# A change to a kernel

A Trainium2 kernel in raw Bass. Each change is traced through the code before it is run; then its result is given, and at the end why.

## The inputs

From the reference program:

~~~python
kernel_name = 'mk_conv_attn_hybrid_d2_conv_nhwc512_r2_d53e91'
~~~

The reference program's inputs, by name, type and shape:

~~~text
x: float32 [4, 32, 32, 256]
L0_conv_W_theta: float32 [256, 32]
L0_conv_b_theta: float32 [32]
L0_conv_W_phi: float32 [256, 32]
L0_conv_b_phi: float32 [32]
L0_conv_W_g: float32 [256, 32]
L0_conv_b_g: float32 [32]
L0_conv_W_out: float32 [32, 256]
L0_conv_b_out: float32 [256]
L1_attn_w_qkv: float32 [768, 256]
L1_attn_w_out: float32 [256, 256]
L1_attn_b_out: float32 [256]
L1_ffn_W_gate: float32 [256, 16]
L1_ffn_W1: float32 [16, 256, 512]
L1_ffn_W2: float32 [16, 512, 256]
~~~

## The kernel

This version passes the check below. Parts that the changes do not touch are left out, as marked.

~~~python
from contextlib import ExitStack
import concourse.bass as bass
from concourse import mybir
P = 128
ALU = mybir.AluOpType
ACT = mybir.ActivationFunctionType
AX = mybir.AxisListType
F32 = mybir.dt.float32
BF16 = mybir.dt.bfloat16
I32 = mybir.dt.int32
U32 = mybir.dt.uint32
HEADS = 8
PINV_ITERS = 6
EPS_LN = 1e-5
QUADS = 4
class Chain:
    def __init__(self, sem, per_pass=0):
        self.sem, self.per_pass, self.n = sem, per_pass, 0
    def link(self, eng, ins, i=None):
        self.n += 1
        ins.then_inc(self.sem, 1)
        eng.wait_ge(self.sem, self.n if i is None else i * self.per_pass + self.n)
    def close(self):
        assert self.n == self.per_pass, ("steps of a pass", self.n)
def conv_attn_nystrom_moe_kernel(
    nc, x, w_theta, b_theta, w_phi, b_phi, w_g, b_g, w_out0, b_out0, w_qkv, w_out1, b_out1, w_gate, w1, w2, out,
):
    B, HH, WW, D = x.shape
    N = HH * WW
    T = B * N
    NT = N // P
    TT = T // P
    KC = D // P
    F = w_theta.shape[1]
    HD = D // HEADS
    M = P
    RUN = N // M
    GH = P // HD
    NG = HEADS // GH
    E, _, H = w1.shape
    HC = H // P
    BLOCKS = 2 * T // P + E
    SLOT_ROWS = 2 * T
    HALF = N // 2
# ... lines 45 to 48 left out
    xn2_dram = nc.dram_tensor("xn2_scratch", (T, D), F32, kind="Internal").ap()
    y_dram = nc.dram_tensor("y_scratch", (SLOT_ROWS, D), F32, kind="Internal").ap()
    with ExitStack() as ctx:
        def sb(name, shape, dt=F32):
            return ctx.enter_context(nc.sbuf_tensor(name, shape, dt))
        def sem(name):
            return ctx.enter_context(nc.semaphore(name))
        PS = ctx.enter_context(nc.psum_tensor("PS", [P, 8, 512], F32))
# ... lines 57 to 82 left out
        PT = arena[:, 15360:17408].rearrange("p (b n) -> p b n", b=2)
# ... lines 84 to 88 left out
        RX = arena[:, 23552:25600].rearrange("p (g h r m) -> p g h r m", g=NG, h=GH, r=2)
        AT = arena[:, 26624:27648].rearrange("p (g n) -> p g n", g=NG)
# ... lines 91 to 98 left out
        OT = low[:, 4864:5376].rearrange("p (b n) -> p b n", b=2)
        inv_T = arena[:, 30208:30720].rearrange("p (b d) -> p b d", b=2)
        head_sum = sb("head_sum", [P, 2, HEADS])
        head_inv = sb("head_inv", [P, 2, HEADS])
# ... lines 103 to 109 left out
        BW = BLOCKS + 4
# ... lines 111 to 135 left out
        both = low[:, 1536:1792].bitcast(BF16)
        weighed = low[:, 1536:2560].rearrange("p (t k e) -> p t k e", k=2, e=E)
        probs = low[:, 2560:3072].rearrange("p (t e) -> p t e", e=E)
        ST = 4
# ... lines 140 to 186 left out
        pr_mm = sem("pr_mm")
        pr_used = sem("pr_used")
        lm_ready = sem("lm_ready")
        pinv_mm = sem("pinv_mm")
# ... lines 191 to 195 left out
        inv_ready = sem("inv_ready")
        inv_mm = sem("inv_mm")
        inv_copied = sem("inv_copied")
        y_head_mm = sem("y_head_mm")
        y_head_ready = sem("y_head_ready")
# ... lines 201 to 242 left out
        PIECE_BANK = {n + 1: (7, 1)[n] if n < NG else (1, 6)[n % 2] for n in range(n_pieces)}
        piece_no = {pg: n + 1 for n, pg in enumerate(pieces)}
        BULK = 24
        FIRST = 4
        UNIT_BANK = dict(enumerate([6, 7, 4, 5, 2, 3, 6, 7, 0, 1, 4, 5, 2, 3, 0, 1, 4, 5, 6, 7, 4, 5, 4, 5]))
        UNIT_BANK.update({-4: 4, -3: 5, -2: 6, -1: 7})
        UNIT_PREV = {6: 0, 7: 1, 10: 2, 11: 3, 12: 4, 13: 5, 14: 8, 15: 9, 20: 16, 21: 17, 22: 20, 23: 21}
# ... lines 250 to 252 left out
        UNITS = 3 * NT
        RAW = 13312
        def s_banks(u):
            return 4 if NT <= u < 2 * NT else (4, 6)[u % 2]
        passed = {e: sem(f"passed_{e}") for e in ("pool", "pe", "dve", "sp")}
        def apart(eng, name):
            eng.sem_inc(passed[name], 1)
# ... lines 260 to 279 left out
            def deviation(t, i):
                pool_steps.link(pool, pool.tensor_scalar(aggr[:, t, 2:3], aggr[:, t, 1:2], EPS_LN, None, ALU.add), i)
                return pool.tensor_tensor(aggr[:, t, 3:4], aggr[:, t, 2:3], minus_half[:], ALU.pow)
            def add_bias(j):
                pool.wait_ge(x_loaded, (j + 1) * 16)
                pool.tensor_tensor(xb, xs, bo0.unsqueeze(1).broadcast_to([P, NT, D]), ALU.add).then_inc(xb_ready, 1)
# ... lines 286 to 305 left out
            def gather(n, b):
                pool.tensor_copy(gather_ix[:, b:b + 1], token_of[:, bass.ds(n, 1)]).then_inc(gix, 1)
                pool.wait_ge(gix, n + 1)
                apart(pool, "pool")
                pool.indirect_dma_start(xg[:, b, :], None, xn2_dram,
                                        bass.IndirectOffsetOnAxis(ap=gather_ix[:, b:b + 1], axis=0)).then_inc(xg_loaded[b], 16)
# ... lines 312 to 366 left out
        def transposes(pe, dst_bank, srcs):
            for n, s in enumerate(srcs):
                mm = pe.transpose(PS[0:s.shape[1], dst_bank, n * P:n * P + s.shape[0]], s, ident[0:s.shape[0], 0:s.shape[0]])
            return mm
        @block.tensor
        def _(pe):
# ... lines 373 to 378 left out
            pe.wait_ge(prep_copied, 4)
            pe.wait_ge(weights_loaded, 16 * 13)
            i = 0
            def bulk_free(n):
                if n in UNIT_PREV:
                    last = UNIT_PREV[n]
                    pe.wait_ge(bulk_act if last % 2 else bulk_dve, (act_count if last % 2 else dve_count)(i, last))
            def bulk_done(n):
                pe.wait_ge(bulk_dve, dve_count(i, n))
                pe.wait_ge(bulk_act, act_count(i, n))
            def turn(n, src, half):
                for c in range(KC):
                    bulk_free(n + c)
                    srcs = [src[:, 4 * half + t, c * P:(c + 1) * P] for t in range(4)]
                    transposes(pe, UNIT_BANK[n + c], srcs).then_inc(bulk_mm, 1)
            def project(bank, w, m, half, src):
                for c in range(KC):
                    mm = pe.matmul(PS[0:m, bank, :], w[c], src[:, c, half * 512:half * 512 + 512],
                                   start=c == 0, stop=c == KC - 1)
                return mm
            def project_tpg(half):
                project(6 + half, [w_tpg[:, c, :] for c in range(KC)], 3 * F, half, x0T).then_inc(tpg_mm, 1)
            def turn_g(j):
                pe.wait_ge(tpg_ready, j * 2 + 2)
                apart(pe, "pe")
                for t in range(NT):
                    mm = pe.transpose(PS[:, 0, t * F:(t + 1) * F], gT[0:F, t * P:(t + 1) * P], ident[0:F, 0:F])
                mm.then_inc(gt_mm, 1)
            def scores(u, k):
                b = s_banks(u)
                if k == 0 and u == 2 * NT + 1:
                    pe.wait_ge(pinv_ev, (i + 1) * n_pieces)
                elif k == 0 and NT < u <= 2 * NT:
                    pe.wait_ge(s_exp, i * UNITS + u)
                elif k == 0 and u >= 2:
                    pe.wait_ge(s_exp, i * UNITS + u - 1)
                if u < NT:
                    ops = thT[:, u * P:(u + 1) * P], phT[:, k * 512:(k + 1) * 512]
                elif u < 2 * NT:
                    h = u - NT
                    ops = (ql_bd[:, h // GH, (h % GH) * M:(h % GH + 1) * M],
                           kT[:, h // GH, k * 512:(k + 1) * 512])
                else:
                    t = u - 2 * NT
                    ops = qT[:, k, t * P:(t + 1) * P], kl_bd[:, k, :]
                mm = pe.matmul(PS[:, b + k, :], ops[0], ops[1], start=True, stop=True)
                if k == 1:
                    mm.then_inc(s_mm, 1)
            pe.wait_ge(x_loaded, 16)
            turn(-4, xs, 0)
            turn(-2, xs, 1)
            bulk_done(-1)
            for half in range(2):
                project_tpg(half)
            turn_g(0)
            for k in range(2):
                scores(0, k)
            with pe.Fori(0, B) as i:
                def copied(u):
                    pe.wait_ge(t_act, i * UNITS + u + 1)
                    if u >= 2 * NT:
                        pe.wait_ge(t_dve, i * NT + u - 2 * NT + 1)
                def turn_probs(u, k):
                    if k == 0:
                        pe.wait_ge(s_exp, i * UNITS + u + 1)
                        if u >= 1:
                            copied(u - 1)
                    mm = transposes(pe, 2 + k, [Pm[:, u % 2, (4 * k + n) * P:(4 * k + n + 1) * P] for n in range(4)])
                    if k == 1:
                        mm.then_inc(t_mm, 1)
                def turn_inverses(t):
                    pe.wait_ge(inv_ready, i * NT + t + 1)
                    if t >= 2:
                        pe.wait_ge(ot_ready, i * UNITS + 2 * NT + t - 1)
                    for g in range(NG):
                        for j in range(QUADS):
                            h = g * GH + j
                            mm = pe.matmul(PS[HD * j:HD * j + HD, 0, g * P:(g + 1) * P], head_inv[:, t % 2, h:h + 1].broadcast_to([P, HD]),
                                           ident[:], start=True, stop=True, tile_position=(0, HD * j))
                    mm.then_inc(inv_mm, 1)
                def values(u):
                    copied(u)
                    if u >= 1:
                        pe.wait_ge(ot_ready, i * UNITS + u)
                    if u >= NT and u < 2 * NT and u - NT >= 1:
                        pe.wait_ge(pr_used, i * UNITS + u)
                    if u >= 2 * NT:
                        pe.wait_ge(inv_copied, i * NT + min(u - 2 * NT + 2, NT))
                    pt = lambda n: PT[:, u % 2, n * P:(n + 1) * P]
                    if u < 2 * NT:
                        for r in range(2):
                            for j in range(QUADS):
                                n = 2 * j + r
                                vals = g_sb[:, n, :] if u < NT else v[:, n, (u - NT) * HD:(u - NT + 1) * HD]
                                mm = pe.matmul(PS[HD * j:HD * j + HD, 0, 0:P], vals, pt(n), start=r == 0, stop=r == 1,
                                               tile_position=(0, HD * j))
                    else:
                        for g in range(NG):
                            for j in range(QUADS):
                                mm = pe.matmul(PS[HD * j:HD * j + HD, 0, 256 + g * P:256 + (g + 1) * P], Y_sb[:, g * GH + j, :],
                                               pt(g * GH + j), start=True, stop=True, tile_position=(0, HD * j))
                    mm.then_inc(pv_mm, 1)
                def finish(u):
                    pe.wait_ge(ot_ready, i * UNITS + u + 1)
                    if u >= 1:
                        pe.wait_ge(pr_used, i * UNITS + u)
                    if u < NT:
                        mm = pe.matmul(PS[:, 1, 0:D], OT[:, u % 2, 0:P], wo0_sb, start=True, stop=True)
                    elif u < 2 * NT:
                        mm = pe.matmul(PS[:, 0, 256:256 + HD], OT[:, u % 2, 0:P], stacked_ident[:], start=True, stop=True)
                    else:
                        for c in range(KC):
                            mm = pe.matmul(PS[:, 1, 0:D], OT[:, u % 2, c * P:(c + 1) * P], wT_out1[:, c, :],
                                           start=c == 0, stop=c == KC - 1)
                    mm.then_inc(pr_mm, 1)
                def qk(n, r, half):
                    bulk_free(n)
                    project(UNIT_BANK[n], [wT_qkv[:, c, r * P:(r + 1) * P] for c in range(KC)], P, half, xT).then_inc(bulk_mm, 1)
                for k in range(2):
                    scores(1, k)
                pe.wait_ge(g_ready, i + 1)
                for s in range(NT + 2):
                    for k in range(2):
                        if s < NT:
                            turn_probs(s, k)
                    for k in range(2):
                        if s + 2 < NT:
                            scores(s + 2, k)
                    if 1 <= s <= NT:
                        values(s - 1)
                    if s >= 2:
                        finish(s - 2)
                    if s == NT - 1:
                        pe.wait_ge(xn_ready, i * NT + NT // 2)
                        turn(0, xn, 0)
                    if s == NT:
                        bulk_done(1)
                        for r in range(2):
                            qk(2 + r, r, 0)
                copied(NT - 1)
                for r in range(2, 2 * KC):
                    qk(2 + r, r, 0)
                pe.wait_ge(xn_ready, (i + 1) * NT)
                turn(6, xn, 1)
                bulk_done(7)
                pe.wait_ge(ot_ready, i * UNITS + NT)
                for r in range(2 * KC):
                    qk(8 + r, r, 1)
# ... lines 527 to 529 left out
                        mm = pe.matmul(PS[:, 6, r * M:(r + 1) * M], wT_qkv[:, c, r * P:(r + 1) * P], xm[:, c, :],
                                       start=c == 0, stop=c == KC - 1)
                mm.then_inc(lm_mm, 1)
                def value_rows(n):
                    bulk_free(n)
                    for t2 in range(2):
                        t = 2 * (n - 12) + t2
                        for c in range(KC):
                            mm = pe.matmul(PS[:, UNIT_BANK[n], t2 * D:(t2 + 1) * D], xT[:, c, t * P:(t + 1) * P],
                                           wT_qkv[:, c, 2 * D:3 * D], start=c == 0, stop=c == KC - 1)
                    mm.then_inc(bulk_mm, 1)
                value_rows(12)
                value_rows(13)
                bulk_done(11)
                pe.wait_ge(lm_ready, i + 1)
                for g in range(NG):
                    pe.matmul(PS[:, PIECE_BANK[g + 1], :], q_lm[:, g, :], kl_bd[:, g, :], start=True, stop=True).then_inc(pinv_mm, 1)
                for k in range(2):
                    scores(NT, k)
                value_rows(14)
                pe.wait_ge(pinv_in, i * NG + 2)
                value_rows(15)
                bulk_done(13)
                def inverse_piece(p, g, pair):
                    k = piece_no[(p, g, pair)]
                    pe.wait_ge(pinv_ev, i * n_pieces + k - 2)
                    bank = PS[:, PIECE_BANK[k], :]
                    if p == "transpose":
                        mm = transposes(pe, PIECE_BANK[k], [RX[:, g, h, 1, :] for h in range(GH)])
                    elif p == "norm 1":
                        mm = pe.matmul(bank, ones[:], RX[:, g, :, 1, :], start=True, stop=True)
                    elif p == "norm inf":
                        mm = pe.matmul(bank, ones[:], AT[:, g, :], start=True, stop=True)
                    elif p == "start":
                        for h in range(GH):
                            at = AT[:, g, h * M:(h + 1) * M]
                            mm = pe.matmul(bank[:, h * M:(h + 1) * M], at, at, start=True, stop=True)
                    elif p < PINV_ITERS - 1:
                        for h in (2 * pair, 2 * pair + 1):
                            o = (h % 2) * 2 * M
                            mm = pe.matmul(bank[:, o:o + 2 * M], RX[:, g, h, 0, :], RX[:, g, h].rearrange("p r m -> p (r m)"),
                                           start=True, stop=True)
                    else:
                        for h in range(GH):
                            mm = pe.matmul(bank[:, h * M:(h + 1) * M], RX[:, g, h, 0, :], RX[:, g, h, 1, :], start=True, stop=True)
                    mm.then_inc(pinv_mm, 1)
                for s in range(NT + 1):
                    mine = slot_pieces.get(s, [])
                    if s >= 2:
                        finish(NT + s - 2)
                    for k in range(2):
                        if s < NT:
                            turn_probs(NT + s, k)
                    if s == 0:
                        bulk_done(15)
                    for k in range(2):
                        if s < NT:
                            scores(NT + s + 1, k)
                        for piece in mine[k:k + 1]:
                            inverse_piece(*piece)
                    if 1 <= s <= NT:
                        values(NT + s - 1)
                    for piece in mine[2:]:
                        inverse_piece(*piece)
                def head_values(hs):
                    pe.wait_ge(pr_used, i * UNITS + NT + hs[-1] + 1)
                    for h in hs:
                        mm = pe.matmul(PS[:, 1, h * HD:(h + 1) * HD], RX[:, h // GH, h % GH, 1, :], W_sb[:, h, :],
                                       start=True, stop=True)
                    return mm
                for k in range(2):
                    scores(2 * NT + 1, k)
                head_values(range(HEADS - 2))
                finish(2 * NT - 1)
                for s in range(NT + 2):
                    if s < NT:
                        turn_inverses(s)
                        for k in range(2):
                            turn_probs(2 * NT + s, k)
                    if s == 0:
                        head_values(range(HEADS - 2, HEADS)).then_inc(y_head_mm, 1)
                    for k in range(2):
                        if s + 2 < NT:
                            scores(2 * NT + s + 2, k)
                    if s == 0:
                        pe.wait_ge(y_head_ready, i + 1)
                    if 1 <= s <= NT:
                        values(2 * NT + s - 1)
                    if s >= 2:
                        finish(2 * NT + s - 2)
                    if s == NT - 2:
                        pe.wait_ge(x_loaded, (i + 2) * 16)
                        turn(16, xs, 0)
                    if s == NT - 1:
                        pe.wait_ge(xn2_ready, i * NT + NT // 2)
                        turn(18, xn, 0)
                        turn(20, xs, 1)
                    if s == NT:
                        bulk_done(21)
                        project_tpg(0)
                    if s == NT + 1:
                        project_tpg(1)
                def gate(half):
                    for c in range(KC):
                        mm = pe.matmul(PS[0:E, 2 + half, :], wgate_sb[:, c, :], xT[:, c, half * 512:half * 512 + 512],
                                       start=c == 0, stop=c == KC - 1)
                    mm.then_inc(gate_mm, 1)
                gate(0)
                pe.wait_ge(xn2_ready, (i + 1) * NT)
                turn(22, xn, 1)
                turn_g(i + 1)
                bulk_done(23)
                gate(1)
                for k in range(2):
                    scores(0, k)
                pe.wait_ge(gate_ready, i * 2 + 2)
                apart(pe, "pe")
                for t in range(NT):
                    mm = pe.transpose(PS[:, 1, t * E:(t + 1) * E], gateT[0:E, t * P:(t + 1) * P], ident[0:E, 0:E])
                mm.then_inc(gate_mm, 1)
            pe.wait_ge(hot_ready, 1)
            pe.matmul(PS[:, 0, :], lower_h[:], both, start=True, stop=True)
            pe.matmul(PS[:, 1, :], ones_h[:], both, start=True, stop=True).then_inc(rank_mm, 1)
            def place(s, b, first=False):
                pe.wait_ge(sel_ready, s + 1)
                pe.wait_ge(rows_scaled, s + 1)
                for j in range(2 * ST):
                    mm = pe.matmul(PS[:, 2, 0:2 * BLOCKS], hot_lo[:, b, j, :], hot_val[:, b, :, j, :],
                                   start=first and j == 0, stop=False, skip_group_check=True)
                mm.then_inc(sel_used, 1)
            for b in range(2):
                place(b, b, first=b == 0)
            with pe.Fori(1, TT // ST // 2) as i:
                for b in range(2):
                    place(2 * i + b, b)
            pe.wait_ge(tables_ready, 1)
            def turn_rows(b, r, p, m):
                pe.wait_ge(xg_loaded[b], 16 * (r + 1))
                transposes(pe, p, [xg[:, b, c * P:(c + 1) * P] for c in range(KC)]).then_inc(xt_mm, 1)
            def hidden(n, p, e):
                pe.wait_ge(xgT_ready, n + 1)
                pe.wait_ge(experts_loaded, e * 32 + 32)
                for c in range(KC):
                    mm = pe.matmul(PS[:, 2 + p, :], xgT[:, p, c, :], w1_sb[:, bass.ds(e * (KC * H) + c * H, H)],
                                   start=c == 0, stop=c == KC - 1)
                mm.then_inc(h_mm, 1)
# ... lines 676 to 697 left out
        def _(act):
            act.wait_ge(weights_loaded, 16 * 13)
            i = 0
            def bulk(n, dst, scale=1.0):
                act.wait_ge(bulk_mm, mm_count(i, n))
                act.activation(dst, PS[:, UNIT_BANK[n], :], ACT.Identity, scale=scale).then_inc(bulk_act, 1)
            def tpg_out(j, half):
                act.wait_ge(tpg_mm, j * 2 + half + 1)
                for k, dst in enumerate((thT, phT, gT)):
                    rows = slice(F * k, F * k + F)
                    ins = act.activation(dst[0:F, half * 512:half * 512 + 512], PS[rows, 6 + half, :], ACT.Identity, bias=bias_col[rows, :])
                ins.then_inc(tpg_ready, 1)
# ... lines 710 to 713 left out
            with act.Fori(0, B) as i:
                def exponentials(u):
                    act.wait_ge(s_max, i * UNITS + u + 1)
                    if u >= 2:
                        act.wait_ge(t_mm, i * UNITS + u - 1)
                    src = PS[:, s_banks(u):s_banks(u) + 2, :].rearrange("p b n -> p (b n)")
                    if u < 2 * NT:
                        if u == NT:
                            act.wait_ge(pr_used, i * UNITS + NT)
                        act.activation(Pm[:, u % 2, :], src, ACT.Exp, bias=neg_max[:, u % 2, 0:1],
                                       accum_out=row_sum[:, u % NT:u % NT + 1]).then_inc(s_exp, 1)
                    else:
# ... lines 726 to 729 left out
                        ins.then_inc(s_exp, 1)
                def turned(u):
                    act.wait_ge(t_mm, i * UNITS + u + 1)
                    if u >= 2:
                        act.wait_ge(pv_mm, i * UNITS + u - 1)
                    if u < 2 * NT:
                        act.copy(PT[:, u % 2, :], PS[:, 2:4, :].rearrange("p b n -> p (b n)")).then_inc(t_act, 1)
                    else:
                        act.copy(PT[:, u % 2, 0:512], PS[:, 2, :]).then_inc(t_act, 1)
                exponentials(0)
                for s in range(NT):
                    if s + 1 < NT:
                        exponentials(s + 1)
                    turned(s)
                bulk(1, xT[:, 1, 0:512])
                bulk(3, qT[:, 1, 0:512], scale=HD ** -0.5)
# ... lines 746 to 755 left out
                for s in range(NT):
                    turned(NT + s)
                    exponentials(NT + s + 1)
                for s in range(NT):
                    if s + 1 < NT:
                        exponentials(2 * NT + s + 1)
                    turned(2 * NT + s)
                    if s == NT - 1:
                        bulk(17, x0T[:, 1, 0:512])
# ... lines 765 to 774 left out
            def scale_rows(s, b, again):
                act.wait_ge(hi_ready, s + 1)
                if again:
                    act.wait_ge(sel_used, s - 1)
                for k in range(2):
                    ins = act.activation(hot_val[:, b, 0, k::2, :], hot_hi[:, b, k::2, :], ACT.Copy, scale=row_no[:, k:k + 1])
                ins.then_inc(rows_scaled, 1)
# ... lines 782 to 795 left out
        def _(dve):
# ... lines 797 to 819 left out
            def bulk(n, dst, scale=None):
                dve.wait_ge(bulk_mm, mm_count(i, n))
                src = PS[:, UNIT_BANK[n], :]
                if scale is not None:
                    cp = dve.tensor_scalar(dst, src, scale, None, ALU.mult)
                else:
                    cp = dve.tensor_copy(dst, src)
                cp.then_inc(bulk_dve, 1)
            def maxima(u, pass_no=None):
                dve.wait_ge(s_mm, (i if pass_no is None else pass_no) * UNITS + u + 1)
                if u >= 2:
                    dve.wait_ge(s_exp, i * UNITS + u - 1)
                src = PS[:, s_banks(u):s_banks(u) + 2, :].rearrange("p b n -> p (b n)")
                dst = neg_max[:, u % 2, 0:1]
                if u >= 2 * NT:
                    src, dst = src.rearrange("p (h m) -> p h m", m=M), neg_max[:, u % 2, :]
                dve.tensor_reduce(dst, src, AX.X, ALU.max, negate=True).then_inc(s_max, 1)
            def g_out(j):
                dve.wait_ge(gt_mm, j + 1)
                dve.tensor_copy(misc[:, 0, :], PS[:, 0, 0:NT * F]).then_inc(g_ready, 1)
            bulk(-4, x0T[:, 0, 0:512])
            bulk(-2, x0T[:, 0, 512:1024])
            g_out(0)
            maxima(0)
            with dve.Fori(0, B) as i:
                link = lambda ins: dve_steps.link(dve, ins, i)
                def inverses(t):
                    u = 2 * NT + t
                    dve.wait_ge(s_exp, i * UNITS + u + 1)
                    if t >= 2:
                        dve.wait_ge(inv_mm, i * NT + t - 1)
                    dve.reciprocal(head_inv[:, t % 2, :], head_sum[:, u % 2, :]).then_inc(inv_ready, 1)
                def turned(t):
                    u = 2 * NT + t
                    dve.wait_ge(t_mm, i * UNITS + u + 1)
                    dve.wait_ge(pv_mm, i * UNITS + u - 1)
                    dve.tensor_copy(PT[:, u % 2, 512:1024], PS[:, 3, :]).then_inc(t_dve, 1)
                def out_t(u):
                    dve.wait_ge(pv_mm, i * UNITS + u + 1)
                    if u >= 2:
                        dve.wait_ge(pr_mm, i * UNITS + u - 1)
                    if u < 2 * NT:
                        dve.tensor_copy(OT[:, u % 2, 0:P], PS[:, 0, 0:P]).then_inc(ot_ready, 1)
                    else:
                        dve.wait_ge(inv_copied, i * NT + u - 2 * NT + 1)
                        dve.tensor_tensor(OT[:, u % 2, :], PS[:, 0, 256:512], inv_T[:, u % 2, :], ALU.mult).then_inc(ot_ready, 1)
                def moments(row, t, done):
                    link(dve.bn_stats(stats[:, 0:6], row))
                    apart(dve, "dve")
                    dve.bn_aggr(aggr[:, t, 0:2], stats[:, 0:6]).then_inc(done, 1)
                def norm(row, t):
                    return dve.tensor_scalar(xn[:, t, :], row, aggr[:, t, 0:1], aggr[:, t, 3:4], ALU.subtract, ALU.mult)
                def t2_row(t):
                    return t2_all[:, bass.ds(i * NT + t, 1), :].rearrange("p o d -> p (o d)")
                def norm0(t):
                    dve.wait_ge(dev_ready, i * NT + t + 1)
                    norm(x1[:, t, :], t).then_inc(xn_ready, 1)
                def norm1(t):
                    dve.wait_ge(dev2_ready, i * NT + t + 1)
                    norm(t2_row(t), t).then_inc(xn2_ready, 1)
                def rows0(t):
                    u = t
                    link(dve.reciprocal(row_inv[:, t:t + 1], row_sum[:, t:t + 1]))
                    dve.wait_ge(pr_mm, i * UNITS + u + 1)
                    dve.scalar_tensor_tensor(x1[:, t, :], PS[:, 1, 0:D], row_inv[:, t:t + 1], xb[:, t, :],
                                             ALU.mult, ALU.add).then_inc(pr_used, 1)
                    dve.wait_ge(pr_used, i * UNITS + u + 1)
                    moments(x1[:, t, :], t, x1_done)
                def rows1(t):
                    u = 2 * NT + t
                    dve.wait_ge(pr_mm, i * UNITS + u + 1)
                    dve.wait_ge(x1b_ready, i * NT + t + 1)
                    dve.tensor_tensor(t2_row(t), PS[:, 1, 0:D], x1[:, t, :], ALU.add).then_inc(pr_used, 1)
                    dve.wait_ge(pr_used, i * UNITS + u + 1)
                    apart(dve, "dve")
                    moments(t2_row(t), t, x2_done)
                maxima(1)
                dve.wait_ge(xb_ready, i + 1)
                for s in range(NT + 2):
                    if s + 2 < NT:
                        maxima(s + 2)
                    if 1 <= s <= NT:
                        out_t(s - 1)
                    if s >= 2:
                        rows0(s - 2)
                        if s == 3:
                            dve.wait_ge(xn_free, i + 1)
                        if s >= 3:
                            norm0(s - 3)
                    if s == NT - 1:
                        bulk(0, xT[:, 0, 0:512])
                    if s == NT:
                        bulk(2, qT[:, 0, 0:512], scale=HD ** -0.5)
                bulk(4, kT[:, 0, 0:512])
                norm0(NT - 1)
                bulk(6, xT[:, 0, 512:1024])
                dve.wait_ge(bulk_act, act_count(i, 7))
                dve.wait_ge(bulk_dve, dve_count(i, 6))
                for c in range(KC):
                    ins = dve.tensor_reduce(xm[:, c, :], xT[:, c, :].rearrange("p (m r) -> p m r", r=RUN), AX.X, ALU.add)
                ins.then_inc(xm_ready, 1)
                bulk(8, qT[:, 0, 512:1024], scale=HD ** -0.5)
                bulk(10, kT[:, 0, 512:1024])
                dve.wait_ge(lm_mm, i + 1)
                for j in range(GH):
                    rows = slice(HD * j, HD * j + HD)
                    sums = PS[rows, 6, :].rearrange("p (a g m) -> p a g m", a=2, g=NG)
                    dve.tensor_scalar(ql_bd[rows, :, j * M:(j + 1) * M], sums[:, 0], HD ** -0.5 / RUN, None, ALU.mult)
                    dve.tensor_scalar(kl_bd[rows, :, j * M:(j + 1) * M], sums[:, 1], 1.0 / RUN, None, ALU.mult)
                dve.tensor_scalar(q_lm.rearrange("p g m -> p (g m)"), PS[:, 6, 0:NG * M], HD ** -0.5 / RUN, None, ALU.mult).then_inc(lm_ready, 1)
                scale_c = small[:, 8:16]
                heads = lambda ap: ap.rearrange("p (h m) -> p h m", m=M)
                spread = lambda ap: ap.unsqueeze(2).broadcast_to([P, GH, M])
                for g in range(NG):
                    bank = heads(PS[:, PIECE_BANK[g + 1], :])
                    dve.wait_ge(pinv_mm, i * n_pieces + g + 1)
                    link(dve.tensor_reduce(small[:, 16 + 4 * g:20 + 4 * g], bank, AX.X, ALU.max, negate=True))
                    dve.tensor_tensor(RX[:, g, :, 1, :], bank, spread(small[:, 16 + 4 * g:20 + 4 * g]), ALU.add).then_inc(pinv_in, 1)
                bulk(12, v[:, 0:2, :].rearrange("p t d -> p (t d)"))
                maxima(NT)
                for g in range(NG):
                    dve.wait_ge(pinv_exp, i * NG + g + 1)
                    link(dve.tensor_reduce(small[:, 56 + 4 * g:60 + 4 * g], RX[:, g, :, 1, :], AX.X, ALU.add))
                    link(dve.reciprocal(small[:, 24:28], small[:, 56 + 4 * g:60 + 4 * g]))
                    dve.tensor_tensor(RX[:, g, :, 1, :], RX[:, g, :, 1, :], spread(small[:, 24:28]), ALU.mult).then_inc(pinv_ev, 1)
                    if g == 0:
                        bulk(14, v[:, 4:6, :].rearrange("p t d -> p (t d)"))
                def inverse_piece(p, g, pair):
                    k = piece_no[(p, g, pair)]
                    dve.wait_ge(pinv_mm, i * n_pieces + k)
                    done = lambda ins: ins.then_inc(pinv_ev, 1)
                    A, bank = RX[:, g, :, 1, :], PS[:, PIECE_BANK[k], :]
                    if p == "transpose":
                        done(dve.tensor_copy(AT[:, g, :], bank))
                    elif p == "norm 1":
                        done(dve.tensor_reduce(small[:, 28 + 4 * g:32 + 4 * g], heads(bank), AX.X, ALU.max))
                    elif p == "norm inf":
                        link(dve.tensor_reduce(small[:, 36:40], heads(bank), AX.X, ALU.max))
                        link(dve.tensor_tensor(small[:, 40:44], small[:, 28 + 4 * g:32 + 4 * g], small[:, 36:40], ALU.mult))
                        link(dve.reciprocal(scale_c[:, g * GH:(g + 1) * GH], small[:, 40:44]))
                        done(dve.tensor_scalar(small[:, 48 + 4 * g:52 + 4 * g], scale_c[:, g * GH:(g + 1) * GH], -1.0, None, ALU.mult))
                    elif p == "start":
                        for h in range(GH):
                            ins = dve.scalar_tensor_tensor(RX[:, g, h, 0, :], bank[:, h * M:(h + 1) * M],
                                                           small[:, 48 + 4 * g + h:49 + 4 * g + h], ident[:], ALU.mult, ALU.add)
                        done(ins)
                    elif p < PINV_ITERS - 1:
                        src = bank.rearrange("p (h r m) -> p h r m", r=2, m=M)
                        mine = RX[:, g, 2 * pair:2 * pair + 2]
                        dve.tensor_copy(mine[:, :, 0, :], src[:, :, 0, :])
                        done(dve.tensor_tensor(mine[:, :, 1, :], src[:, :, 1, :], mine[:, :, 1, :], ALU.add))
                    else:
                        done(dve.tensor_tensor(A, heads(bank), A, ALU.add))
                for s in range(NT + 2):
                    if s >= 2:
                        h = s - 2
                        link(dve.reciprocal(row_inv[:, h:h + 1], row_sum[:, h:h + 1]))
                        dve.wait_ge(pr_mm, i * UNITS + NT + h + 1)
                        dve.tensor_scalar(W_sb[:, h, :], PS[:, 0, 256:256 + HD], row_inv[:, h:h + 1], None, ALU.mult).then_inc(pr_used, 1)
                    mine = slot_pieces.get(s, [])
                    for piece in mine[0:1]:
                        inverse_piece(*piece)
                    if s < NT:
                        maxima(NT + s + 1)
                    for piece in mine[1:2]:
                        inverse_piece(*piece)
                    if 1 <= s <= NT:
                        out_t(NT + s - 1)
                    for piece in mine[2:]:
                        inverse_piece(*piece)
                maxima(2 * NT + 1)
                inverses(0)
                for s in range(NT + 2):
                    if s == 0:
                        dve.wait_ge(y_head_mm, i + 1)
                        dve.tensor_tensor(Y_sb, PS[:, 1, 0:D].rearrange("p (h d) -> p h d", d=HD),
                                          scale_c.unsqueeze(2).broadcast_to([P, HEADS, HD]), ALU.mult).then_inc(y_head_ready, 1)
                    if s < NT:
                        dve.wait_ge(inv_mm, i * NT + s + 1)
                        dve.tensor_copy(inv_T[:, s % 2, :], PS[:, 0, 0:D]).then_inc(inv_copied, 1)
                        turned(s)
                    if 1 <= s <= NT:
                        out_t(2 * NT + s - 1)
                    if s + 2 < NT:
                        maxima(2 * NT + s + 2)
                    if s + 1 < NT:
                        inverses(s + 1)
                    if s >= 2:
                        rows1(s - 2)
                        if s >= 3:
                            norm1(s - 3)
                    if s == NT - 1:
                        bulk(16, x0T[:, 0, 0:512])
                    if s == NT:
                        bulk(18, xT[:, 0, 0:512])
                        bulk(20, x0T[:, 0, 512:1024])
                norm1(NT - 1)
                bulk(22, xT[:, 0, 512:1024])
                g_out(i + 1)
                dve.wait_ge(gate_mm, 3 * i + 2)
                dve.tensor_copy(gateT[0:E, 512:1024], PS[0:E, 3, :]).then_inc(gate_ready, 1)
                maxima(0, i + 1)
                dve.wait_ge(gate_mm, 3 * i + 3)
                link(dve.tensor_copy(logits[:, bass.ds(i * NT, NT), :].rearrange("p t e -> p (t e)"), PS[:, 1, 0:NT * E]))
                dve.memset(small[:, 4:5], 0.0).then_inc(sample_done, 1)
                dve_steps.close()
            link = lambda ins: dve_chain2.link(dve, ins)
            spread = lambda ap, n: ap.unsqueeze(2).broadcast_to([ap.shape[0], ap.shape[1], n])
            for t in range(TT):
                ins = dve.max(out=top[:, t, :], in_=logits[:, t, :])
            link(ins)
            dve.tensor_tensor(gates[:], top[:, :, 0:2], spread(top[:, :, 0], 2), ALU.subtract)
            dve.tensor_tensor(probs, logits[:], spread(top[:, :, 0], E), ALU.subtract).then_inc(probs_in, 1)
            for t in range(TT):
                ins = dve.max_index(out=top_i[:, t, :], in_max=top[:, t, :], in_values=logits[:, t, :])
            link(ins)
            link(dve.tensor_copy(pick[:], top_i[:, :, 0:2]))
            link(dve.tensor_tensor(oh.rearrange("p t k e -> p (t k) e"), iota_e[:].unsqueeze(1).broadcast_to([P, 2 * TT, E]),
                                   spread(pick[:].rearrange("p t k -> p (t k)"), E), ALU.is_equal))
            by_t = lambda ap: ap.rearrange("p (t e) -> p t e", e=E)
            dve.tensor_tensor(by_t(both), oh[:, :, 0, :], oh[:, :, 1, :], ALU.add).then_inc(hot_ready, 1)
            dve.wait_ge(probs_exp, 1)
            link(dve.tensor_reduce(prob_sum[:, 0, :], probs, AX.X, ALU.add))
            link(dve.reciprocal(prob_sum[:, 1, :], prob_sum[:, 0, :]))
            dve.tensor_tensor(gates[:], gates[:], spread(prob_sum[:, 1, :], 2), ALU.mult)
            dve.wait_ge(rank_mm, 1)
            by_e = lambda ap: ap.rearrange("p (e t) -> p e t", e=E)
            counts = PS[:, 1, :].rearrange("p (t e) -> p e t", e=E)
            link(dve.tensor_copy(by_e(total), counts))
            link(dve.tensor_tensor_scan(run, total, zero_col[:].broadcast_to([P, TT * E]), 0.0, ALU.add, ALU.add))
            link(dve.tensor_tensor(total, run, total, ALU.subtract))
            first, last = by_e(total)[:, :, 0], by_e(run)[:, :, TT - 1]
            link(dve.tensor_tensor(col_e[:, 0, :], last, first, ALU.subtract))
            link(dve.tensor_scalar(col_ei[:], col_e[:, 0, :], float(P - 1), None, ALU.add))
            link(dve.tensor_scalar(col_ei[:], col_ei[:], 7, 7, ALU.logical_shift_right, ALU.logical_shift_left))
            link(dve.tensor_copy(col_e[:, 1, :], col_ei[:]))
            link(dve.tensor_tensor_scan(col_e[:, 2, :], col_e[:, 1, :], zero_col[:].broadcast_to([P, E]), 0.0, ALU.add, ALU.add))
            link(dve.tensor_tensor(col_e[:, 3, :], col_e[:, 2, :], col_e[:, 1, :], ALU.subtract))
            link(dve.tensor_tensor(col_e[:, 4, :], col_e[:, 3, :], first, ALU.subtract))
            link(dve.tensor_tensor(by_e(total), by_e(total), spread(col_e[:, 4, :], TT), ALU.add))
            link(dve.tensor_tensor(by_t(run), by_t(PS[:, 0, :]), by_e(total).rearrange("p e t -> p t e"), ALU.add))
            link(dve.tensor_tensor(weighed, oh, by_t(run).unsqueeze(2).broadcast_to([P, TT, 2, E]), ALU.mult))
            link(dve.tensor_reduce(pos[:], weighed.rearrange("p t k e -> p (t k) e"), AX.X, ALU.add))
            link(dve.tensor_copy(pos_i[:, 0], pos[:]))
            dve.tensor_scalar(pos_i[:, 1], pos_i[:, 0], P - 1, None, ALU.bitwise_and)
            link(dve.tensor_scalar(pos_i[:, 2], pos_i[:, 0], 7, None, ALU.logical_shift_right))
            dve.tensor_copy(pos_lo[:], pos_i[:, 1])
            link(dve.tensor_copy(pos_hi[:], pos_i[:, 2]))
            def select(s, b, again):
                mine = bass.ds(s * (2 * ST), 2 * ST)
                row_of_all = lambda ap, n: ap[:].unsqueeze(1).broadcast_to([P, 2 * ST, n])
                if again:
                    dve.wait_ge(rows_scaled, s - 1)
                    dve.wait_ge(sel_used, s - 1)
                dve.tensor_tensor(hot_hi[:, b], row_of_all(iota_hi, BLOCKS), spread(pos_hi[:, mine], BLOCKS),
                                  ALU.is_equal).then_inc(hi_ready, 1)
                dve.tensor_tensor(hot_lo[:, b], row_of_all(iota_lo, P), spread(pos_lo[:, mine], P), ALU.is_equal)
                dve.wait_ge(hi_ready, s + 1)
                dve.tensor_tensor(hot_val[:, b, 1], hot_hi[:, b], spread(tile_no[:].rearrange("p t k -> p (t k)")[:, mine], BLOCKS),
                                  ALU.mult).then_inc(sel_ready, 1)
            for b in range(2):
                select(b, b, False)
            with dve.Fori(1, TT // ST // 2) as i:
                for b in range(2):
                    select(2 * i + b, b, True)
            link(dve.tensor_tensor(ended, spread(iota_blk[:], E), col_e[:, 2, :].unsqueeze(1).broadcast_to([P, BW, E]), ALU.is_ge))
            dve.memset(slot[:, 0, :], 0.0)
            link(dve.tensor_reduce(slot[:, 2, :], ended, AX.X, ALU.add))
            dve.tensor_scalar(expert_of[:], slot[:, 2, :], float(E - 1), None, ALU.min)
# ... lines 1089 to 1098 left out
            def rows_turned(n, p):
                dve.wait_ge(xt_mm, n + 1)
                dve.tensor_copy(xgT[:, p].rearrange("p c n -> p (c n)"), PS[:, p, 0:D]).then_inc(xgT_ready, 1)
            rows_turned(0, 0)
            rows_turned(1, 1)
            def expert_copies(i, u, again):
                n, p = i * 4 + u, u % 2
                dve.wait_ge(ht_mm, n + 2)
                dve.tensor_copy(hT[:, p].rearrange("p c n -> p (c n)"), PS[:, 4 + p, :]).then_inc(hT_ready, 1)
                dve.wait_ge(h_mm, n + 1)
                rows_turned(n + 2, p)
                dve.wait_ge(y_mm, n + 1)
                if again:
                    dve.wait_ge(y_stored[u], i * 16)
                dve.tensor_copy(y_sb[:, u, :], PS[:, 6 + p, 0:D]).then_inc(y_copied, 1)
# ... lines 1114 to 1128 left out
_INS = ['x', 'L0_conv_W_theta', 'L0_conv_b_theta', 'L0_conv_W_phi', 'L0_conv_b_phi', 'L0_conv_W_g', 'L0_conv_b_g',
        'L0_conv_W_out', 'L0_conv_b_out', 'L1_attn_w_qkv', 'L1_attn_w_out', 'L1_attn_b_out', 'L1_ffn_W_gate',
        'L1_ffn_W1', 'L1_ffn_W2']
_OUTS = [((4, 32, 32, 256), 'float32')]
def kernel(**inputs):
# ... lines 1134 to 1139 left out
    for name in _INS:
        a = _np.ascontiguousarray(inputs[name])
        arrays[f"in_{name}_dram"] = a
        args.append(nc.dram_tensor(f"in_{name}_dram", a.shape, _mybir.dt.from_np(a.dtype), kind="ExternalInput").ap())
    for i, (shape, dtype) in enumerate(_OUTS):
        dt = _mybir.dt.from_np(_np.dtype(dtype))
        args.append(nc.dram_tensor(f"out_{i}_dram", shape, dt, kind="ExternalOutput").ap())
# ... lines 1147 to 1150 left out
~~~

## The check

Each version is built for the chip and then run in the instruction-level simulator with its race detector on. The run must end, and the outputs must be finite and agree with the reference within bounds. A version can fail by a data race, a semaphore race, a deadlock, NaN or inf, wrong values, a read of memory that it has not written, or a refusal by the build. The simulator fills memory that was never written with NaN and refuses most reads of bytes that still belong to an earlier tile.

## Change 1, to the kernel above

~~~diff
--- before.py
+++ after.py
@@ -599,8 +599,8 @@
                     return mm
                 for k in range(2):
                     scores(2 * NT + 1, k)
+                finish(2 * NT - 1)
                 head_values(range(HEADS - 2))
-                finish(2 * NT - 1)
                 for s in range(NT + 2):
                     if s < NT:
                         turn_inverses(s)
@@ -971,6 +971,9 @@
                     else:
                         done(dve.tensor_tensor(A, heads(bank), A, ALU.add))
                 for s in range(NT + 2):
+                    if s == NT + 1:
+                        inverses(0)
+                        maxima(2 * NT + 1)
                     if s >= 2:
                         h = s - 2
                         link(dve.reciprocal(row_inv[:, h:h + 1], row_sum[:, h:h + 1]))
@@ -987,23 +990,23 @@
                         out_t(NT + s - 1)
                     for piece in mine[2:]:
                         inverse_piece(*piece)
-                maxima(2 * NT + 1)
-                inverses(0)
                 for s in range(NT + 2):
+                    if s < NT:
+                        dve.wait_ge(inv_mm, i * NT + s + 1)
+                        dve.tensor_copy(inv_T[:, s % 2, :], PS[:, 0, 0:D]).then_inc(inv_copied, 1)
+                        turned(s)
                     if s == 0:
                         dve.wait_ge(y_head_mm, i + 1)
                         dve.tensor_tensor(Y_sb, PS[:, 1, 0:D].rearrange("p (h d) -> p h d", d=HD),
                                           scale_c.unsqueeze(2).broadcast_to([P, HEADS, HD]), ALU.mult).then_inc(y_head_ready, 1)
-                    if s < NT:
-                        dve.wait_ge(inv_mm, i * NT + s + 1)
-                        dve.tensor_copy(inv_T[:, s % 2, :], PS[:, 0, 0:D]).then_inc(inv_copied, 1)
-                        turned(s)
+                    if 1 <= s < NT - 1:
+                        inverses(s + 1)
                     if 1 <= s <= NT:
                         out_t(2 * NT + s - 1)
                     if s + 2 < NT:
                         maxima(2 * NT + s + 2)
-                    if s + 1 < NT:
-                        inverses(s + 1)
+                    if s == 0:
+                        inverses(1)
                     if s >= 2:
                         rows1(s - 2)
                         if s >= 3:
~~~

### Trace

1. Inventory of the diff.
 - PE: `finish(2 * NT - 1)` moves ahead of `head_values(range(HEADS - 2))`. It touches bank 0 columns 256:288, bank 1, `pr_mm`, `pr_used` and `ot_ready`.
 - DVE, inverse loop: at `s == NT + 1`, `inverses(0)` and then `maxima(2 * NT + 1)` now run ahead of the `W_sb` step for h = 7. They touch `head_inv` slot 0, `inv_ready`, banks 6/7, `neg_max` and `s_max`.
 - DVE, last loop: the `inv_T` copy and `turned(s)` precede the `Y_sb` product. `inverses(s + 1)` for s = 1..6 precedes `out_t`. `inverses(1)` at s = 0 stays after `maxima`. These touch bank 0, bank 1, bank 3, `inv_copied`, `t_dve` and `y_head_ready`.
 Here N = 1024, NT = 8, UNITS = 24, HD = 32; counts below are for pass i = 0.

2. PE swap. `finish(15)` waits `ot_ready` >= 16 and `pr_used` >= 15, then writes `PS[:, 0, 256:256 + HD]` and raises `pr_mm` to 16. `head_values(0..5)` waits `pr_used` >= 14, writes bank 1 and reads `W_sb` of heads 0..5. Is bank 1 free? `scores(17, 0)` has already waited `pinv_ev` >= n_pieces, so every inverse piece is evacuated. Values and bank 1 are sound. After the swap, the largest `pr_used` count PE holds on reaching the last loop is still 15.

3. DVE at s = 9: can the early waits be met? `inverses(0)` needs `s_exp` 17. `maxima(16)` ran at DVE s = 7, and ACT issues `exponentials(16)` after `turned(15)`, whose `t_mm` 16 needs only PE `turn_probs(15)`. `maxima(17)` needs `s_mm` 18 from `scores(17)`, which needs the pieces; PE's slots end at 8, so none remains for DVE s = 9. Part of `exponentials` is left out, but its printed waits are reachable. There is no cycle here.

4. What did `inv_ready` order before? DVE formerly ran the h = 7 step, which reads `PS[:, 0, 256:256 + HD]` into `W_sb`, then `maxima(17)` and `inverses(0)`. PE's `turn_inverses(0)` waits `inv_ready` >= 1, so it followed that bank 0 read. Now `inverses(0)` raises `inv_ready` to 1 before the h = 7 read has even been issued.

5. Does another wait close that gap? PE's new stream is `finish(15)`, six matmuls of `head_values`, then `turn_inverses(0)`. The first has `pr_used` >= 15, covering units 0..14, hence h = 6. The second asks for 14. `turn_inverses(0)` asks only for `inv_ready` 1, since its `ot_ready` wait applies at `t >= 2`. The h = 7 read raises `pr_used` to 16, first demanded by `head_values(range(6, 8))`, which stands after `turn_inverses(0)` and `turn_probs(16)`. Nothing on PE waits for the h = 7 read before the writes at `PS[HD*j:HD*j+HD, 0, g*P:(g+1)*P]`.

6. Is it a conflict when the columns are 0:256 against 256:288? Both accesses are in bank 0 and cover all four quadrants. The Trainium skill's PSUM page says a TensorE write and a VectorE read on one bank and quadrant collide even at disjoint columns, and that the hardware does not arbitrate. The code guards the same pair elsewhere: `values(u)` for attention units writes columns 0:128 yet waits `pr_used` >= u for the read of columns 256:288. DVE's h = 7 read starts on `pr_mm` 16, from the matmul PE issued just before these writes, so they can overlap. This one stays open.

7. Last loop, s = 0. The `inv_T` copy waits `inv_mm` 1, and `turned(0)` waits `t_mm` 17 and `pv_mm` 15; PE reaches both before `y_head_ready`. The `Y_sb` product then waits `y_head_mm` 1. `inverses(1)` still follows the bank 0 copy, so `turn_inverses(1)` is ordered after it.

8. Middle trip, s = 3. `inverses(4)` waits `s_exp` 21, and `maxima(20)` ran at s = 2, so no cycle forms. Might `turn_inverses(4)` now outrun `out_t(18)` on bank 0? It waits `ot_ready` >= 19, which is unit 18. `head_inv` slot 0 is guarded by `inv_mm` >= 3. Last use, s = 6: `inverses(7)` waits `s_exp` 24, `maxima(23)` having run at s = 5.

9. `head_sum` reuse: `inverses(t)` still precedes `maxima(2 * NT + t + 2)`, which gates the exponentials rewriting that slot. `neg_max` slot 1 is guarded by `s_exp` 16. The `link` steps keep their number, so `close` holds.

10. Weighing: no deadlock or changed value follows from the printed waits. The missing order between the h = 7 read and `turn_inverses(0)` exists in every pass, whatever the timing. The forecast is that the race detector reports a PSUM bank 0 conflict between PE and DVE.

Verdict before the run: it fails with a data race (chance of passing: 7 in 100).

### Result

The version failed with a data race.

~~~text
PsumBankConflict: PSUM bank conflict (core 0): DVE READ(PS) and the earlier PE WRITE(PS) both use PSUM bank 0, partitions 0-31, and nothing orders them: the earlier instruction is PE instruction #489 and engine DVE is only synchronized with PE instructions through #478.
Prior Instruction I-1326 :  PE Matmult out=[dt.float32@PS_set+128:[[4096, 32], [1, 128]]] in=[dt.float32@ident_set:[[128, 128], [1, 128]], dt.float32@head_inv_set+4:[[16, 128], [0, 32]]] start_tensor_calc=True stop_tensor_calc=True tile_size=(128, 32) tile_position=(0, 0) 
Current Instruction I-3220 : DVE TensorScalarPtr wait:S[pr_mm]>=R[DVE_tmp_3156] out=[dt.float32@low_set+3808:[[5632, 128], [1, 32]]] in=[dt.float32@PS_set+256:[[4096, 128], [1, 32]], dt.float32@row_inv_set+7:[[8, 128], [1, 1]]] op0=AluOpType.mult reverse0=False op1=AluOpType.bypass reverse1=False apply_transpose=False is_tensor_scalar_addr=False is_scalar_tensor_tensor=False is_tensor_tensor_scan=False negate_second_output=False  update:S[pr_used]++1
~~~

## Trying a fix

Step 5 found this fault. I-1326 is the g = 1 matmul of `turn_inverses(0)` (`PS+128`, PE #489). I-3220 is the h = 7 `W_sb` read (`PS+256`, `row_inv+7`), synchronized only through PE #478. PE needs `pr_used` 16 before that write.

~~~diff
--- before.py
+++ after.py
@@ -602,4 +602,5 @@
                 finish(2 * NT - 1)
                 head_values(range(HEADS - 2))
+                pe.wait_ge(pr_used, i * UNITS + 2 * NT)
                 for s in range(NT + 2):
                     if s < NT:
~~~

The wait puts the h = 7 read before every bank 0 write of `turn_inverses(0)`. DVE reaches that read through `s_exp` 17, `s_mm` 18 and `pr_mm` 16, none of which needs PE work behind the new wait, so no cycle is seen. Later early inverses stay covered by `ot_ready` for t >= 2, and `inverses(1)` keeps its place. The left-out ACT lines and arena overlaps remain the risk. Chance of passing: 90 in 100.

The patched version passed the check.

The pass confirms that `pr_used` 16 closes the conflict and that no further fault shows in the simulator, so the forecast's doubt about left-out ACT lines did not come true; the patched version was not run on a chip. It cures the fault and keeps every moved line. It gives up the overlap of `turn_inverses(0)` with the h = 7 read. `turn_probs(2 * NT)`, on banks 2 and 3, stands behind the wait too. No other printed place needs mending.

## Why change 1 failed

In the passing kernel DVE issued `maxima(2 * NT + 1)` and `inverses(0)` after the h = 7 read, so `pe.wait_ge(inv_ready, i * NT + t + 1)` ordered that read as well. The rule that decides is in the Trainium skill's PSUM page: a TensorE write and a VectorE read on one bank and quadrant collide even at disjoint columns, unarbitrated. On a chip the two could overlap, which could end in error 1004 and wrong data in `W_sb` (not run).

The trace in hindsight. The forecast was right. Steps 4 to 6 decided it. The recounts hold: `pr_used` 15 and 16, `s_exp` 17, 21 and 24, `ot_ready` 19, `head_inv` slot 0 guarded by `inv_mm` 3. One detail is wrong: step 6 says that PE issued the `pr_mm` 16 matmul just before these writes, but after the swap six `head_values` matmuls stand between them, as step 5 lists. No wait stands there that covers the h = 7 read, so the conclusion holds. Step 3 leans on `exponentials`, partly left out, and says so. The failing run stopped at the conflict and could not by itself bear out step 10's absence of deadlock. The patched version ran to its end with the moved DVE lines in place and one more wait on PE, which supports it.

To carry over. When an instruction that raises a semaphore is moved ahead of a PSUM access on its engine, check whether the engine that waits on that semaphore then reads or writes the same bank and quadrant, even at other columns, and whether any other wait of its covers the access.
